# A change to a kernel

A Trainium2 kernel in raw Bass. Each change is traced through the code before it is run; then its result is given, and at the end why.

## The inputs

The reference program's inputs, by name, type and shape:

~~~text
x: float32 [8, 128, 256]
ctx_512: float32 [8, 128, 64]
g_xattn: float32 [2]
g_ffn: float32 [2]
L0_ffn_w_gate_up: float32 [1408, 256]
L0_ffn_w_down: float32 [256, 704]
L1_xattn_Wq: float32 [2048, 256]
L1_xattn_w_kc_q: float32 [16, 128, 192]
L1_xattn_w_kc_kv: float32 [16, 128, 64]
L1_xattn_W_qr: float32 [16, 192, 64]
L1_xattn_W_kr: float32 [16, 64, 64]
L1_xattn_Wo: float32 [256, 2048]
L1_ffn_w_up_q: int32 [1024, 256]
L1_ffn_w_up_scale: float32 [1024, 4]
L1_ffn_b_up: float32 [1024]
L1_ffn_w_up_lora_a: float32 [256, 16]
L1_ffn_w_up_lora_b: float32 [16, 1024]
L1_ffn_w_down_q: int32 [256, 1024]
L1_ffn_w_down_scale: float32 [256, 16]
L1_ffn_b_down: float32 [256]
L1_ffn_w_down_lora_a: float32 [1024, 16]
L1_ffn_w_down_lora_b: float32 [16, 256]
~~~

## The kernel

This version passes the check below. Parts that the changes do not touch are left out, as marked.

~~~python
from contextlib import ExitStack
import concourse.bass as bass
import numpy as np
from concourse import mybir
ACT = mybir.ActivationFunctionType
ALU = mybir.AluOpType
X = mybir.AxisListType.X
F32 = mybir.dt.float32
BF16 = mybir.dt.bfloat16
I32 = mybir.dt.int32
P = 128
NB, S, D = 8, 128, 256
DC = D // P
CTX = 64
LN_EPS = 1e-5
HD, KV, G = 8, 8, 4
KP = KV // 2
# ... lines 18 to 30 left out
H1, DCQ, R = 16, 192, 64
HP = H1 // 2
QT = 4
PT2 = HP // QT
CW = 3 * P
FH = 1024
HC = FH // P
LR = 16
BLK = 64
def stacked_ffn_attention_kernel(nc, x, ctx_kv, g_xattn, g_ffn, w1, w2, wq, kcq, kckv, wqr_t, wkr_t, wo_t,
                                 upq_t, ups_t, b_up, up_a_t, up_b, dnq_t, dns_t, b_dn, dn_a_t, dn_b,
                                 ident_in, cosq, sinq, cosk, sink, out):
    with ExitStack() as stack:
# ... lines 44 to 47 left out
        def sem(name):
            return stack.enter_context(nc.semaphore(name))
        PA = [psum("PA0"), psum("PA1")]
        PB = [psum("PB0"), psum("PB1")]
        PAb = [t[:, :].bitcast(BF16) for t in PA]
        PBb = [t[:, :].bitcast(BF16) for t in PB]
        ident = sb("ident", [P, P])
        ident_b = sb("ident_b", [P, P], BF16)
        onesf = sb("onesf", [P, P])
        ones_b = sb("ones_b", [P, P], BF16)
# ... lines 58 to 61 left out
        tf = sb("tf", [P, 2])
# ... lines 63 to 74 left out
        WD = sb("WD", [P, HC, D])
        b3 = sb("b3", [P, FH + D], BF16)
# ... lines 77 to 84 left out
        qp = area1[:, 3072:4096].rearrange("p (a s) -> p a s", a=HP)
# ... lines 86 to 88 left out
        h2T = area1[:, 8192:9216].rearrange("p (a s) -> p a s", a=HC)
# ... lines 90 to 105 left out
        at0, x1, xh2, xqm, dn0, x2, xh3, x3, xh4, yo = (share() for _ in range(10))
# ... lines 107 to 109 left out
        xT3 = rest[:, 1024:1408].rearrange("p (c s) -> p c s", s=P)
        xT4 = rest[:, 1408:1664].rearrange("p (c s) -> p c s", s=P)
# ... lines 112 to 145 left out
        nm1 = sb("nm1", [P, 8, H1], BF16)
        mT1 = sb("mT1", [3 * H1, P], BF16)
# ... lines 148 to 153 left out
        def many(name, n):
            return [sem(f"{name}{i}") for i in range(n)]
        l_const, l_w1, l_w2, l_small = sem("l_const"), sem("l_w1"), sem("l_w2"), sem("l_small")
        l_heads, l_rope, l_out, l_up, l_dn = many("l_heads", 4), sem("l_rope"), many("l_out", 2), sem("l_up"), sem("l_dn")
        l_x0, l_ctx0, l_ctx1, l_mrow0, l_mrow1, stored = (sem("l_x0"), sem("l_ctx0"), sem("l_ctx1"), sem("l_mrow0"),
                                                          sem("l_mrow1"), sem("stored"))
        pool_setup, dve_setup, gates_ready = sem("pool_setup"), sem("dve_setup"), sem("gates_ready")
        w1q_ready, w2q_ready, diag_ready = sem("w1q_ready"), sem("w2q_ready"), sem("diag_ready")
        ffn0_full, ffn0_taken = sem("ffn0_full"), sem("ffn0_taken")
        fold_full, fold_taken, fold_lora = many("fold_full", 2), many("fold_taken", 2), sem("fold_lora")
        lora_added = sem("lora_added")
        ln_ve, ln_pow = many("ln_ve", 4), many("ln_pow", 4)
        dve_link = sem("dve_link")
        sq_ready = sem("sq_ready")
        k_part, sk_ready, v_ready = many("k_part", 4), sem("sk_ready"), sem("v_ready")
        qT_full, kT_full, qst_ready, kst_ready = sem("qT_full"), sem("kT_full"), sem("qst_ready"), sem("kst_ready")
        s0_full, max0_done = many("s0_full", KP), many("max0_done", KP)
        nm0_ready, mT0_full, mT0_ready = sem("nm0_ready"), sem("mT0_full"), sem("mT0_ready")
        s0T_full, exp0_done = many("s0T_full", KP), many("exp0_done", KP)
        pv0_full, ot_ready, oT_full = sem("pv0_full"), sem("ot_ready"), sem("oT_full")
        x1_ready = sem("x1_ready")
        xq_ready = sem("xq_ready")
        xqT_full, xqT_ready, gate_full, up_full = sem("xqT_full"), sem("xqT_ready"), sem("gate_full"), sem("up_full")
        gs_ready, us_ready, th_ready = sem("gs_ready"), sem("us_ready"), sem("th_ready")
        hq_ready = sem("hq_ready")
        hqT_full, hqT_ready, dn0_full = sem("hqT_full"), sem("hqT_ready"), sem("dn0_full")
        dn0_ready, x2_ready = sem("dn0_ready"), sem("x2_ready")
        kr_part, kr_ready, xh3_ready = many("kr_part", 2), sem("kr_ready"), sem("xh3_ready")
        xT3_full, xT3_ready = sem("xT3_full"), sem("xT3_ready")
        ql_full, qs_ready, qp_full, qp_ready = many("ql_full", QT), many("qs_ready", QT), many("qp_full", QT), many("qp_ready", QT)
        s1_full, max1_done = many("s1_full", 2), many("max1_done", 2)
        nm1_ready, mT1_full, mT1_ready = sem("nm1_ready"), sem("mT1_full"), sem("mT1_ready")
        s1T_full, exp1_done, pv1_full = many("s1T_full", 2), many("exp1_done", 2), many("pv1_full", 2)
# ... lines 187 to 193 stand in the diff
            with eng.Fori(1, NB - 1) as i:
                step(i, True, True)
            step(NB - 1, False, True)
            after()
        def value(eng, n):
            return n if isinstance(n, int) else eng.snap(n)
        def wait(eng, s, n):
            if not (isinstance(n, int) and n <= 0):
                eng.wait_ge(s, n)
# ... lines 203 to 205 left out
        wqrT, wkrT = fold[0][:, 0:HP * CW], fold[0][:, HP * CW:HP * CW + H1 * R]
# ... lines 207 to 215 left out
        def _(sp):
# ... lines 217 to 228 left out
            sp.dma_start(b_in[:, 0:FH], b_up.partition_broadcast(3)).then_inc(l_small, 16)
            sp.dma_start(b_in[:, FH:FH + D], b_dn.partition_broadcast(3)).then_inc(l_small, 16)
# ... lines 231 to 246 left out
            sp.dma_start(upq.rearrange("p (c h) -> p c h", c=DC), upq_t.rearrange("(c p) h -> p c h", p=P)).then_inc(l_up, 16)
# ... lines 248 to 251 left out
            sp.dma_start(dnq.rearrange("p (c d) -> p c d", c=HC), dnq_t.rearrange("(c p) d -> p c d", p=P)).then_inc(l_dn, 16)
# ... lines 253 to 266 left out
            def maxima0(n):
                wait(sp, mT0_ready, value(sp, n + 1))
                for e in range(2):
                    for c in range(3):
                        sp.dma_start(Qst[64 * e + KROWS + c:64 * e + KROWS + c + 1, :, :],
                                     mT0[c * HQ + e * 16:c * HQ + e * 16 + 16, :]).then_inc(l_mrow0, 16)
            def maxima1(n):
                wait(sp, mT1_ready, value(sp, n + 1))
                for c in range(3):
                    sp.dma_start(Mrow[c:c + 1, :, :], mT1[c * H1:(c + 1) * H1, :]).then_inc(l_mrow1, 16)
            def store(n):
                wait(sp, y_ready, value(sp, n + 1))
                sp.dma_start(batch(out, n), yo).then_inc(stored, 16)
            def before():
                load_batch(0)
                maxima0(0)
# ... lines 283 to 295 stand in the diff
            nc.gpsimd.memset(onesf[:], 1.0).then_inc(pool_setup, 1)
            nc.gpsimd.memset(neghalf[:], -0.5).then_inc(pool_setup, 1)
            nc.gpsimd.memset(Sq[:, :, KROWS:64], 0.0).then_inc(pool_setup, 1)
            nc.gpsimd.memset(Sk[:, :, MROWS:64], 0.0).then_inc(pool_setup, 1)
            nc.gpsimd.memset(Sk[:, :, KROWS:MROWS], 1.0).then_inc(pool_setup, 1)
            nc.gpsimd.memset(Vaug[:, :, HD:HD + 1], 1.0).then_inc(pool_setup, 1)
            nc.gpsimd.memset(Vaug[:, :, HD + 1:32], 0.0).then_inc(pool_setup, 1)
            nc.gpsimd.memset(KR[:, 2 * CTX:2 * CTX + 1], 1.0).then_inc(pool_setup, 1)
            nc.gpsimd.memset(b3[:], 0.0).then_inc(pool_setup, 1)
            nc.gpsimd.memset(M[:], 0.0).then_inc(pool_setup, 1)
            pool.wait_ge(l_const, 16 * 7)
            def power(n, v):
                wait(pool, ln_ve[n], v)
                nc.gpsimd.tensor_tensor(rv[n][:, 1:2], rv[n][:, 0:1], neghalf[:], ALU.pow).then_inc(ln_pow[n], 1)
# ... lines 310 to 314 left out
            def keys0(n):
                t, v = value(pool, n), value(pool, n + 1)
                wait(pool, l_ctx0, value(pool, 16 * n + 16))
                wait(pool, kT_full, t)
                nc.gpsimd.tensor_tensor(slots[:, :, :, 0, :], cv.unsqueeze(2).broadcast_to(twice), one2, ALU.mult).then_inc(k_part[0], 1)
# ... lines 320 to 323 left out
                nc.gpsimd.tensor_tensor(slots[:, :, :, 1, :], rk1[:].unsqueeze(2).broadcast_to(twice), one2, ALU.mult).then_inc(k_part[2], 1)
# ... lines 325 to 327 left out
                nc.gpsimd.tensor_tensor(slots[:, :, 0, 2, :], rk2[:], one, ALU.mult).then_inc(sk_ready, 1)
                wait(pool, pv0_full, t)
                nc.gpsimd.tensor_tensor(Vaug[:, :, 0:HD], cv, one, ALU.mult).then_inc(v_ready, 1)
            def keys1(n):
                v = value(pool, n + 1)
                wait(pool, l_ctx1, value(pool, 16 * n + 16))
                nc.gpsimd.tensor_tensor(kt1[:], ctx1[:], ck[:], ALU.mult).then_inc(kr_part[0], 1)
                nc.gpsimd.tensor_tensor(kt2[:, 0:32], ctx1[:, 32:64], sk[:, 0:32], ALU.mult)
                nc.gpsimd.tensor_tensor(kt2[:, 32:64], ctx1[:, 0:32], sk[:, 32:64], ALU.mult).then_inc(kr_part[1], 1)
                wait(pool, kr_part[0], v)
                wait(pool, kr_part[1], v)
                wait(pool, pv1_full[1], value(pool, n))
                nc.gpsimd.tensor_tensor(KR[:, 0:2 * CTX].rearrange("p (a c) -> p a c", a=2),
                                        kt1[:].unsqueeze(1).broadcast_to([P, 2, CTX]),
                                        kt2[:].unsqueeze(1).broadcast_to([P, 2, CTX]), ALU.add).then_inc(kr_ready, 1)
            def before():
                power(0, 1)
                keys0(0)
                power(1, 1)
# ... lines 347 to 362 stand in the diff
            nc.scalar.activation(tx[:], gx[:], ACT.Tanh).then_inc(gates_ready, 1)
            nc.scalar.activation(tf[:], gf[:], ACT.Tanh).then_inc(gates_ready, 1)
            act.wait_ge(gates_ready, 2)
            for c in range(DC):
                act.wait_ge(ffn0_full, 1 + c)
                nc.scalar.copy(W1T[:, c, :], PAb[c][:, 0:FO]).then_inc(ffn0_taken, 1)
            act.wait_ge(ffn0_full, 3)
            nc.scalar.copy(W2T[:, 0:IC - 1, :], PAb[0][:, 0:(IC - 1) * D].rearrange("p (c d) -> p c d", d=D))
            nc.scalar.copy(W2T[0:ILAST, IC - 1, :], PAb[0][0:ILAST, (IC - 1) * D:IC * D]).then_inc(ffn0_taken, 1)
            act.wait_ge(ffn0_full, 4)
            nc.scalar.copy(w1s_b[:, 0:1024], PA[1][:]).then_inc(ffn0_taken, 1)
            act.wait_ge(ffn0_full, 5)
            nc.scalar.copy(w1s_b[:, 1024:FO], PA[0][:, 0:FO - 1024]).then_inc(ffn0_taken, 1)
            act.wait_ge(ffn0_full, 6)
            nc.scalar.activation(w2s_b[:], PA[1][:, 0:D], ACT.Copy, scale=tf[:, 0:1]).then_inc(ffn0_taken, 1)
            for hg in range(4):
                act.wait_ge(fold_full[0], hg + 1)
                nc.scalar.copy(WC[:, 0, hg * 768:(hg + 1) * 768].rearrange("p (h q) -> p h q", h=4),
                               PB[0][:].rearrange("p (h q) -> p h q", h=4)[:, :, 0:DCQ]).then_inc(fold_taken[0], 1)
            act.wait_ge(pool_setup, 11)
            for pg in range(2):
# ... lines 384 to 389 left out
                nc.scalar.copy(dst[64:128, :, 2, :], src[64:128, :, 2, :]).then_inc(fold_taken[0], 1)
            act.wait_ge(fold_full[0], 7)
            nc.scalar.copy(N2[:, 0:4, :], PB[0][:].rearrange("p (a d) -> p a d", a=4)).then_inc(fold_taken[0], 1)
            def stacks0(v):
                wait(act, qT_full, v)
                nc.scalar.copy(Qst, PAb[0][:, 0:2048].rearrange("p (b s) -> p b s", s=P)).then_inc(qst_ready, 1)
                wait(act, kT_full, v)
                nc.scalar.copy(Kst[:], PAb[1][:, 0:KP * P].rearrange("p (b s) -> p b s", s=P)).then_inc(kst_ready, 1)
            def maxima0(v):
                wait(act, mT0_full, v)
                nc.scalar.copy(mT0[:], PAb[0][0:3 * HQ, 0:P]).then_inc(mT0_ready, 1)
            def exp0(v, kp):
                wait(act, s0T_full[kp], v)
                nc.scalar.activation(PT[:, kp, :], PA[(kp + 1) % 2][:], ACT.Exp, scale=SC0).then_inc(exp0_done[kp], 1)
            def outputs0(v):
                wait(act, pv0_full, v)
                nc.scalar.copy(OT, PA[1][:].rearrange("p (k c) -> p k c", k=2)).then_inc(ot_ready, 1)
            def tokens0(v):
                wait(act, xqT_full, v)
                nc.scalar.copy(xqT, PAb[1][:, 0:DC * P].rearrange("p (c s) -> p c s", s=P)).then_inc(xqT_ready, 1)
# ... lines 410 to 412 left out
            def hidden0(v):
                wait(act, hqT_full, v)
                nc.scalar.copy(hqT[:, 0:IC - 1, :], PAb[0][:, 0:(IC - 1) * P].rearrange("p (c s) -> p c s", s=P))
                nc.scalar.copy(hqT[0:ILAST, IC - 1, :], PAb[0][0:ILAST, (IC - 1) * P:IC * P]).then_inc(hqT_ready, 1)
            def tokens1(v):
                wait(act, xT3_full, v)
                nc.scalar.copy(xT3, PB[0][:, 0:3 * P].rearrange("p (c s) -> p c s", s=P)).then_inc(xT3_ready, 1)
            def queries1(v, j):
                wait(act, qp_full[j], v)
                nc.scalar.copy(qp[:, j * PT2:(j + 1) * PT2, :],
# ... lines 423 to 440 stand in the diff
                for kp in range(KP):
                    exp0(1, kp)
                outputs0(1)
                tokens0(1)
                tanh0(1)
# ... lines 446 to 470 stand in the diff
                    tokens0(w)
                contexts1(v)
# ... lines 473 to 479 stand in the diff
            def step(ins):
                setup[0] += 1
                ins.then_inc(dve_setup, 1)
                dve.wait_ge(dve_setup, setup[0])
            def quantise(w_in, wq_out, c, n, ready):
                step(nc.vector.tensor_reduce(c[:, 0, :], w_in, X, ALU.max, apply_absolute_value=True))
                step(nc.vector.tensor_scalar(c[:, 1, :], c[:, 0, :], 1.0 / QMAX, QEPS, ALU.mult, ALU.max))
                step(nc.vector.reciprocal(c[:, 2, :], c[:, 1, :]))
                for k in range(n):
                    ins = nc.vector.tensor_scalar(w_in[:, k, :], w_in[:, k, :], c[:, 2, k:k + 1], MAGIC, ALU.mult, ALU.add)
                step(ins)
                nc.vector.tensor_scalar(wq_out, w_in, MAGIC, None, ALU.subtract).then_inc(ready, 1)
            dve.wait_ge(l_const, 16 * 7)
            step(nc.vector.tensor_copy(ident_b[:], ident[:]))
# ... lines 494 to 497 left out
            for k in range(OC + 2):
                sc = w1c[:, 1, k:k + 1] if k < OC else w2c[:, 1, k - OC:k - OC + 1]
                nc.vector.tensor_scalar(diag[:, k, :], ident[:], sc, None, ALU.mult).then_inc(diag_ready, 1)
            for hg in range(4):
                dve.wait_ge(fold_full[1], hg + 1)
                nc.vector.tensor_copy(WC[:, 1, hg * 768:(hg + 1) * 768].rearrange("p (h q) -> p h q", h=4),
                                      PB[1][:].rearrange("p (h q) -> p h q", h=4)[:, :, 0:DCQ]).then_inc(fold_taken[1], 1)
# ... lines 505 to 513 left out
            for pg in range(2):
                dve.wait_ge(fold_full[1], 5 + pg)
                src = PB[1][:].rearrange("p (a k c) -> p a k c", a=4, k=4)
# ... lines 517 to 522 left out
            nc.vector.tensor_copy(N2[:, 4:8, :], PB[1][:].rearrange("p (a d) -> p a d", a=4)).then_inc(fold_taken[1], 1)
            dve.wait_ge(l_up, 16 * 5)
            step(nc.vector.scalar_tensor_tensor(WU[:].rearrange("p c h -> p (c h)"), upq, -7.5, ups, ALU.add, ALU.mult))
            for c in range(DC):
                dve.wait_ge(fold_lora, 1 + c)
                nc.vector.tensor_tensor(WU[:, c, :], WU[:, c, :], PB[c][:], ALU.add).then_inc(lora_added, 1)
            dve.wait_ge(l_dn, 16 * 3)
            step(nc.vector.scalar_tensor_tensor(WD[:].rearrange("p c d -> p (c d)"), dnq, -7.5, dns, ALU.add, ALU.mult))
            for c in range(2):
                dve.wait_ge(fold_lora, 3 + c)
# ... lines 533 to 538 stand in the diff
                linked[1] += 1
                ins.then_inc(dve_link, 1)
                wait(dve, dve_link, linked[0] + linked[1])
            def normalise(n, v, src, parts):
                y0, ve, a, b, y1 = rv[n][:, 1:2], rv[n][:, 0:1], rv[n][:, 2:3], rv[n][:, 3:4], rv[n][:, 4:5]
# ... lines 544 to 546 left out
                nc.vector.tensor_scalar(ve, mv[n][:, 1:2], LN_EPS, None, ALU.add).then_inc(ln_ve[n], 1)
                wait(dve, ln_pow[n], v)
                link(nc.vector.scalar_tensor_tensor(a, y0, ve, y0, ALU.mult, ALU.mult))
                link(nc.vector.tensor_scalar(b, a, -0.5, 1.5, ALU.mult, ALU.add))
                link(nc.vector.tensor_tensor(y1, y0, b, ALU.mult))
                for dst, part in parts:
                    ins = nc.vector.tensor_scalar(dst, part, mv[n][:, 0:1], y1, ALU.subtract, ALU.mult)
                return ins
            def minus_parts(m_in, nm, r1, r2, ready):
                link(nc.vector.tensor_scalar(nm(0), m_in, -1.0, None, ALU.mult))
                link(nc.vector.scalar_tensor_tensor(r1, m_in, -1.0, nm(0), ALU.mult, ALU.subtract))
# ... lines 558 to 565 left out
            def queries0(v):
                wait(dve, l_x0, value(dve, 16 * v))
# ... lines 568 to 570 left out
                wait(dve, qT_full, value(dve, v - 1))
# ... lines 572 to 576 left out
            def maximum0(v, kp):
                wait(dve, s0_full[kp], v)
                nc.vector.tensor_reduce(mx0[:].rearrange("p (e k g) -> p e k g", e=2, k=KP)[:, :, kp, :],
                                        PA[kp % 2][:].rearrange("p (e g s) -> p e g s", e=2, s=P), X, ALU.max).then_inc(max0_done[kp], 1)
            def maxima0(v):
                for kp in range(KP):
                    wait(dve, max0_done[kp], v)
                minus_parts(mx0[:], lambda c: nm0[:, c, :], mr1[:], mr2[:], nm0_ready)
            def residual0(v):
# ... lines 586 to 595 left out
                nc.vector.tensor_tensor(x1, x0[:], at0, ALU.add).then_inc(x1_ready, 1)
            def tokens0(v):
                wait(dve, x1_ready, v)
                link(normalise(1, v, x1, [(xh2, x1)]))
                scale_of(xh2, qx)
                nc.vector.tensor_scalar(qx[:, 3:4], qx[:, 1:2], 0.5, None, ALU.mult)
                link(nc.vector.tensor_scalar(xqm, xh2, qx[:, 2:3], MAGIC, ALU.mult, ALU.add))
                nc.vector.tensor_scalar(xq, xqm, MAGIC, None, ALU.subtract).then_inc(xq_ready, 1)
            def hidden0(v):
                wait(dve, gate_full, v)
                nc.vector.scalar_tensor_tensor(gs, PA[0][:, 0:FI], qx[:, 1:2], w1s_b[:, 0:FI], ALU.mult, ALU.mult).then_inc(gs_ready, 1)
                wait(dve, up_full, v)
                nc.vector.scalar_tensor_tensor(us, PA[1][:, 0:FI], qx[:, 3:4], w1s_b[:, FI:FO], ALU.mult, ALU.mult).then_inc(us_ready, 1)
# ... lines 609 to 616 left out
            def residual1(v):
                wait(dve, dn0_full, v)
                nc.vector.scalar_tensor_tensor(dn0, PA[1][:, 0:D], qh[:, 1:2], w2s_b[:], ALU.mult, ALU.mult).then_inc(dn0_ready, 1)
                wait(dve, dn0_ready, v)
                nc.vector.tensor_tensor(x2, x1, dn0, ALU.add).then_inc(x2_ready, 1)
                wait(dve, x2_ready, v)
                normalise(2, v, x2, [(xh3, x2)]).then_inc(xh3_ready, 1)
            def rope1(v, j):
                tile = pairs(PB[(j + 1) % 2])
                wait(dve, ql_full[j], v)
                if j >= 2:
                    wait(dve, qp_full[j - 2], v)
                for dst, table in ((QC[j % 2], cq), (QS[j % 2], sq)):
                    ins = nc.vector.tensor_tensor(pairs(dst), tile, table[:].unsqueeze(1).broadcast_to([P, PT2, CW]), ALU.mult)
                ins.then_inc(qs_ready[j], 1)
            def maxima1(v):
                for e in range(2):
                    wait(dve, s1_full[e], v)
                    nc.vector.tensor_reduce(mx1[:, e * HP:(e + 1) * HP], PB[1 - e][:].rearrange("p (h s) -> p h s", s=P),
                                            X, ALU.max).then_inc(max1_done[e], 1)
                for e in range(2):
                    wait(dve, max1_done[e], v)
                minus_parts(mx1[:], lambda c: nm1[:, c, :], mr3[:], mr4[:], nm1_ready)
            def contexts1(v, e):
                o = PB[e][:].rearrange("p (h c) -> p h c", c=P)
                wait(dve, pv1_full[e], v)
                link(nc.vector.reciprocal(rs1[:, e * HP:(e + 1) * HP], o[:, :, CTX]))
                nc.vector.tensor_tensor(cx.rearrange("p (a e) c -> p a e c", e=2)[:, :, e, :], o[:, :, 0:CTX],
                                        rs1[:, e * HP:(e + 1) * HP].unsqueeze(2).broadcast_to([P, HP, CTX]),
                                        ALU.mult).then_inc(cx_ready[e], 1)
# ... lines 647 to 658 stand in the diff
                    maximum0(1, kp)
                maxima0(1)
                residual0(1)
                tokens0(1)
                hidden0(1)
# ... lines 664 to 666 left out
            def step(i, a, f):
                if a and f:
                    first = linked[0]
                    linked[0] = value(dve, first + (i - 1) * LINKS)
                u, v, w = value(dve, i), value(dve, i + 1), value(dve, i + 2)
# ... lines 672 to 685 stand in the diff
                    residual0(w)
                    tokens0(w)
                contexts1(v, 0)
# ... lines 689 to 694 stand in the diff
                if a and f:
                    assert linked[1] == LINKS
# ... lines 697 to 703 stand in the diff
                return nc.tensor.matmul(out_, lhsT, rhs, start=start, stop=stop, skip_group_check=True)
            pe.wait_ge(w1q_ready, 1)
            for c in range(DC):
                for k in range(OC):
                    ins = nc.tensor.transpose(PAb[c][:, k * P:(k + 1) * P], w1q[:, k, c * P:(c + 1) * P], ident_b[:])
# ... lines 709 to 711 left out
            for c in range(IC):
                w = P if c < IC - 1 else ILAST
                for oc in range(2):
                    ins = nc.tensor.transpose(PAb[0][0:w, c * D + oc * P:c * D + (oc + 1) * P],
                                              w2q[:, oc, c * P:c * P + w], ident_b[:])
# ... lines 717 to 770 left out
            def stacks0(v):
# ... lines 772 to 780 left out
                for b in range(KP):
                    ins = nc.tensor.transpose(PAb[1][:, b * P:(b + 1) * P], Sk[:, 2 * b:2 * b + 2, :].rearrange("p h c -> p (h c)"),
                                              ident_b[:])
                ins.then_inc(kT_full, 1)
            def scores0(v, kp):
                if kp == 0:
                    wait(pe, qst_ready, v)
                    wait(pe, kst_ready, v)
                if kp >= 2:
                    wait(pe, max0_done[kp - 2], v)
                for g in range(G):
                    for e in range(2):
                        r = slice(64 * e, 64 * e + KROWS)
                        ins = mm(PA[kp % 2][:, e * 512 + g * P:e * 512 + (g + 1) * P], Qst[r, kp * G + g, :], Kst[r, kp, :])
                ins.then_inc(s0_full[kp], 1)
# ... lines 796 to 802 stand in the diff
                if kp >= 2:
                    wait(pe, exp0_done[kp - 2], v)
                for e in range(2):
                    r = slice(64 * e, 64 * e + MROWS)
                    ins = mm(PA[(kp + 1) % 2][:, e * 512:(e + 1) * 512], Kst[r, kp, :], Qst[r, kp * G:(kp + 1) * G, :])
                ins.then_inc(s0T_full[kp], 1)
            def values0(v):
# ... lines 810 to 812 left out
                for k in range(KV):
                    j = 32 * (k % 4)
                    ins = mm(PA[1][j:j + 32, (k // 4) * 512:(k // 4 + 1) * 512], Vaug[:, k, :], PT[:, k // 2, (k % 2) * 512:(k % 2 + 1) * 512])
                ins.then_inc(pv0_full, 1)
            def outputs0(v):
                wait(pe, ot_ready, v)
                for b in range(8):
                    ins = nc.tensor.transpose(PA[0][:, b * P:(b + 1) * P], OT[:, b // 4, (b % 4) * P:(b % 4 + 1) * P], ident[:])
                ins.then_inc(oT_full, 1)
            def tokens0(v):
                wait(pe, xq_ready, v)
                for c in range(DC):
                    ins = nc.tensor.transpose(PAb[1][:, c * P:(c + 1) * P], xq[:, c * P:(c + 1) * P], ident_b[:])
                ins.then_inc(xqT_full, 1)
            def gate_up0(v):
                wait(pe, xqT_ready, v)
                for half, full in ((0, gate_full), (1, up_full)):
                    for a, b in ((0, 512), (512, FI)):
                        for c in range(DC):
                            ins = mm(PA[half][:, a:b], xqT[:, c, :], W1T[:, c, half * FI + a:half * FI + b], c == 0, c == DC - 1)
                    ins.then_inc(full, 1)
            def hidden0(v):
                wait(pe, hq_ready, v)
                for c in range(IC):
                    w = P if c < IC - 1 else ILAST
                    ins = nc.tensor.transpose(PAb[0][0:w, c * P:(c + 1) * P], hq[:, c * P:c * P + w], ident_b[:])
                ins.then_inc(hqT_full, 1)
            def down0(v):
                wait(pe, hqT_ready, v)
                for c in range(IC):
# ... lines 843 to 863 stand in the diff
                for k in range(PT2 * 3):
                    w0 = (j * PT2 * 3 + k) * P
                    for c in range(DC):
                        ins = mm(tile[:, k * P:(k + 1) * P], WC[:, c, w0:w0 + P], xT3[:, c, :], c == 0, c == DC - 1)
                ins.then_inc(ql_full[j], 1)
            def project1(v, j):
                tile = PB[(j + 1) % 2]
                wait(pe, qs_ready[j], v)
                for a in range(PT2):
                    p = j * PT2 + a
                    o = tile[:, 768 + a * P:768 + (a + 1) * P]
                    for cs, q in enumerate((QC[j % 2], QS[j % 2])):
                        q0 = a * CW
                        mm(o[0:64, :], M[:, cs, p, 0, :], q[:, q0:q0 + P], cs == 0, False)
                        mm(o[64:128, :], M[:, cs, p, 3, :], q[:, q0 + 2 * P:q0 + 3 * P], cs == 0, False)
# ... lines 879 to 897 stand in the diff
                r = slice(64 * e, 64 * e + 64)
                for a in range(2):
                    o = PB[e][:, a * 512:(a + 1) * 512]
                    mm(o, xT3[r, DC, :], qp[r, 4 * a:4 * a + 4, :], True, False)
                    ins = mm(o, ones_b[:], Mrow[:, e * HP + 4 * a:e * HP + 4 * a + 4, :], False, True)
                ins.then_inc(s1T_full[e], 1)
            def values1(v, e):
                wait(pe, exp1_done[e], v)
                for p in range(HP):
                    ins = mm(PB[e][:, p * P:p * P + CTX + 1], P1T[:, e, p * P:(p + 1) * P], KR[:, CTX:2 * CTX + 1])
                ins.then_inc(pv1_full[e], 1)
            def contexts1(v):
                wait(pe, cx_ready[0], v)
                wait(pe, cx_ready[1], v)
                for p in range(HP):
                    ins = nc.tensor.transpose(PB[0][:, p * P:(p + 1) * P], cx[:, 2 * p:2 * p + 2, :].rearrange("p h c -> p (h c)"), ident[:])
                ins.then_inc(cxT_full, 1)
            def outputs1(v):
                wait(pe, cxT_ready, v)
# ... lines 917 to 948 stand in the diff
                gate_up0(1)
                hidden0(1)
# ... lines 951 to 1007 stand in the diff
    f = np.arange(length, dtype=np.float32)[:, None] * inv[None, :]
    return np.repeat(np.sin(f), 2, axis=-1).astype(np.float32), np.repeat(np.cos(f), 2, axis=-1).astype(np.float32)
def rope_constants():
    sin, cos = rope_table(S, DCQ)
    half = DCQ // 2
    partner = np.concatenate([sin[:, half:], -sin[:, :half]], axis=1)
# ... lines 1014 to 1019 left out
def kernel(x, ctx_512, g_xattn, g_ffn, L0_ffn_w_gate_up, L0_ffn_w_down, L1_xattn_Wq, L1_xattn_w_kc_q, L1_xattn_w_kc_kv,
# ... lines 1021 to 1027 left out
    half = DCQ // 2
# ... lines 1029 to 1050 left out
~~~

## The check

Each version is built for the chip and then run in the instruction-level simulator with its race detector on. The run must end, and the outputs must be finite and agree with the reference within bounds. A version can fail by a data race, a semaphore race, a deadlock, NaN or inf, wrong values, a read of memory that it has not written, or a refusal by the build. The simulator fills memory that was never written with NaN and refuses most reads of bytes that still belong to an earlier tile. The race detector takes semaphore waits and drains, with what follows from them, as order. Queue order serves between TensorE's matmuls and transposes, except in the row-tile case below; on another engine it does not order a compute instruction's write after an earlier compute instruction's read, whatever the distance. It also counts as data races, when nothing orders them, two engines on one PSUM bank and 32-partition quadrant, reads included; two matmuls from different row tiles of one tiling mode into one bank and quadrant; and two Pool instructions in which different Q7 cores both read or both write the same 16 partitions, the cores being counted from each operand's start partition. A wait on an engine's compute instruction covers its earlier compute instructions. Most reads of SBUF or PSUM bytes last written under another tensor's name are refused, padding included.

## Change 1, to the kernel above

~~~diff
--- before.py
+++ after.py
@@ -187,7 +187,7 @@
         cx_ready, cxT_full, cxT_ready = many("cx_ready", 2), sem("cxT_full"), sem("cxT_ready")
         o1_full, x3_ready = sem("o1_full"), sem("x3_ready")
         xh4_ready, xT4_full, xT4_ready = sem("xh4_ready"), sem("xT4_full"), sem("xT4_ready")
-        up1_full, h2T_ready, y_full, y_ready = sem("up1_full"), sem("h2T_ready"), sem("y_full"), sem("y_ready")
+        up1_full, h2T_ready, y_full, y_ready = many("up1_full", 2), many("h2T_ready", 2), sem("y_full"), sem("y_ready")
         def schedule(eng, before, step, after):
             before()
             step(0, True, False)
@@ -283,13 +283,12 @@
             def step(i, a, f):
                 if a:
                     load_batch(i + 1)
+                    maxima0(i + 1)
+                maxima1(i)
                 if f:
                     store(i - 1)
-                if a:
-                    maxima0(i + 1)
-                maxima1(i)
             schedule(sp, before, step, lambda: store(NB - 1))
-            sp.wait_ge(stored, 16 * NB)
+            sp.wait_ge(stored, 16 * (NB + 1))
         @block.gpsimd
         def _(pool):
             nc.gpsimd.memset(ones_b[:], 1.0).then_inc(pool_setup, 1)
@@ -347,16 +346,17 @@
                 keys1(0)
                 power(2, 1)
             def step(i, a, f):
-                v, w = value(pool, i + 1), value(pool, i + 2)
+                u, w = value(pool, i), value(pool, i + 2)
                 if a:
                     power(0, w)
                     keys0(i + 1)
+                if f:
+                    power(3, u)
+                if a:
                     power(1, w)
                     keys1(i + 1)
-                power(3, v)
-                if a:
                     power(2, w)
-            schedule(pool, before, step, lambda: None)
+            schedule(pool, before, step, lambda: power(3, NB))
         @block.scalar
         def _(act):
             act.wait_ge(l_const, 16 * 7)
@@ -423,18 +423,21 @@
                                PB[(j + 1) % 2][:, 768:1024].rearrange("p (a s) -> p a s", s=P)).then_inc(qp_ready[j], 1)
             def maxima1(v):
                 wait(act, mT1_full, v)
-                nc.scalar.copy(mT1[:], PBb[1][0:3 * H1, 0:P]).then_inc(mT1_ready, 1)
+                nc.scalar.copy(mT1[:], PBb[0][0:3 * H1, 0:P]).then_inc(mT1_ready, 1)
             def exp1(v, e):
                 wait(act, s1T_full[e], v)
                 nc.scalar.activation(P1T[:, e, :], PB[e][:], ACT.Exp).then_inc(exp1_done[e], 1)
             def contexts1(v):
                 wait(act, cxT_full, v)
                 nc.scalar.copy(cxT, PB[0][:].rearrange("p (a s) -> p a s", s=P)).then_inc(cxT_ready, 1)
-            def ffn1(v):
+            def ffn_tokens1(v):
                 wait(act, xT4_full, v)
-                nc.scalar.copy(xT4, PB[0][:, 0:DC * P].rearrange("p (c s) -> p c s", s=P)).then_inc(xT4_ready, 1)
-                wait(act, up1_full, v)
-                nc.scalar.activation(h2T, PB[1][:].rearrange("p (c s) -> p c s", s=P), ACT.Relu).then_inc(h2T_ready, 1)
+                nc.scalar.copy(xT4, PA[0][:, 512:512 + DC * P].rearrange("p (c s) -> p c s", s=P)).then_inc(xT4_ready, 1)
+            def relu1(v, half):
+                wait(act, up1_full[half], v)
+                nc.scalar.activation(h2T[:, 4 * half:4 * half + 4, :],
+                                     PB[1][:, 512 * half:512 * half + 512].rearrange("p (c s) -> p c s", s=P),
+                                     ACT.Relu).then_inc(h2T_ready[half], 1)
             def before():
                 stacks0(1)
                 maxima0(1)
@@ -446,25 +449,27 @@
                 hidden0(1)
             def step(i, a, f):
                 u, v, w = value(act, i), value(act, i + 1), value(act, i + 2)
-                if f:
-                    ffn1(u)
                 tokens1(v)
                 if a:
                     stacks0(w)
                 queries1(v, 0)
                 queries1(v, 1)
+                queries1(v, 2)
                 if a:
                     maxima0(w)
-                queries1(v, 2)
-                if a:
-                    exp0(w, 0)
-                    exp0(w, 1)
+                if f:
+                    ffn_tokens1(u)
                 queries1(v, 3)
                 if a:
-                    exp0(w, 2)
-                    exp0(w, 3)
+                    for kp in range(KP):
+                        exp0(w, kp)
+                if f:
+                    relu1(u, 0)
+                maxima1(v)
+                if f:
+                    relu1(u, 1)
+                if a:
                     outputs0(w)
-                maxima1(v)
                 exp1(v, 0)
                 exp1(v, 1)
                 if a:
@@ -473,7 +478,11 @@
                 if a:
                     tanh0(w)
                     hidden0(w)
-            schedule(act, before, step, lambda: ffn1(NB))
+            def after():
+                ffn_tokens1(NB)
+                relu1(NB, 0)
+                relu1(NB, 1)
+            schedule(act, before, step, after)
         @block.vector
         def _(dve):
             setup = [0]
@@ -533,6 +542,7 @@
                 half = WD[:, 4 * c:4 * c + 4, :].rearrange("p c d -> p (c d)")
                 nc.vector.tensor_tensor(half, half, PB[c][:], ALU.add).then_inc(lora_added, 1)
             step(nc.vector.memset(Mrow, 0.0))
+            nc.vector.memset(yo, 0.0).then_inc(stored, 16)
             step(nc.vector.memset(nm1[:, 3:8, :], 0.0))
             dve.wait_ge(gates_ready, 2)
             def link(ins):
@@ -647,12 +657,13 @@
             def residual2(v):
                 wait(dve, o1_full, v)
                 nc.vector.scalar_tensor_tensor(x3, PB[1][:, 0:D], tx[:, 1:2], x2, ALU.mult, ALU.add).then_inc(x3_ready, 1)
+            def tokens1(v):
                 wait(dve, x3_ready, v)
                 normalise(3, v, x3, [(xh4, x3)]).then_inc(xh4_ready, 1)
             def result(v):
                 wait(dve, y_full, v)
-                wait(dve, stored, value(dve, 16 * v - 16))
-                nc.vector.scalar_tensor_tensor(yo, PB[0][:, 0:D], tf[:, 1:2], x3, ALU.mult, ALU.add).then_inc(y_ready, 1)
+                wait(dve, stored, value(dve, 16 * v))
+                nc.vector.scalar_tensor_tensor(yo, PA[1][:, 768:768 + D], tf[:, 1:2], x3, ALU.mult, ALU.add).then_inc(y_ready, 1)
             def before():
                 queries0(1)
                 for kp in range(KP):
@@ -672,14 +683,17 @@
                 if a:
                     queries0(w)
                 rope1(v, 0)
+                rope1(v, 1)
+                if a:
+                    maximum0(w, 0)
+                    maximum0(w, 1)
                 if f:
-                    result(u)
-                rope1(v, 1)
-                if a:
-                    for kp in range(KP):
-                        maximum0(w, kp)
+                    tokens1(u)
+                rope1(v, 2)
+                if a:
+                    maximum0(w, 2)
+                    maximum0(w, 3)
                     maxima0(w)
-                rope1(v, 2)
                 rope1(v, 3)
                 maxima1(v)
                 if a:
@@ -689,6 +703,8 @@
                 contexts1(v, 1)
                 if a:
                     hidden0(w)
+                if f:
+                    result(u)
                 residual2(v)
                 if a:
                     residual1(w)
@@ -697,7 +713,10 @@
                     linked[0], linked[1] = first + (NB - 2) * LINKS, 0
                 else:
                     linked[0], linked[1] = linked[0] + linked[1], 0
-            schedule(dve, before, step, lambda: result(NB))
+            def after():
+                tokens1(NB)
+                result(NB)
+            schedule(dve, before, step, after)
         @block.tensor
         def _(pe):
             def mm(out_, lhsT, rhs, start=True, stop=True):
@@ -796,7 +815,9 @@
             def maxima0(v):
                 wait(pe, nm0_ready, v)
                 nc.tensor.transpose(PAb[0][0:3 * HQ, 0:P], nm0[:].rearrange("p c h -> p (c h)"), ident_b[:]).then_inc(mT0_full, 1)
-            def scores0T(v, kp):
+            def scores0T(v, kp, f):
+                if kp == 1 and f:
+                    wait(pe, xT4_ready, value(pe, v - 2))
                 if kp == 0:
                     wait(pe, mT0_ready, v)
                     wait(pe, l_mrow0, value(pe, 96 * v))
@@ -843,21 +864,15 @@
                     w = P if c < IC - 1 else ILAST
                     ins = mm(PA[1][:, 0:D], hqT[0:w, c, :], W2T[0:w, c, :], c == 0, c == IC - 1)
                 ins.then_inc(dn0_full, 1)
-            def tokens1(v, f):
+            def tokens1(v):
                 wait(pe, xh3_ready, v)
                 wait(pe, kr_ready, v)
-                if f:
-                    wait(pe, xT4_ready, value(pe, v - 1))
                 for c in range(DC):
                     nc.tensor.transpose(PB[0][:, c * P:(c + 1) * P], xh3[:, c * P:(c + 1) * P], ident[:])
                 nc.tensor.transpose(PB[0][:, DC * P:(DC + 1) * P], KR[:, 0:P], ident[:]).then_inc(xT3_full, 1)
-            def latent1(v, j, f):
+            def latent1(v, j):
                 if j == 0:
                     wait(pe, xT3_ready, v)
-                    if f:
-                        wait(pe, h2T_ready, value(pe, v - 1))
-                if j == 1 and f:
-                    wait(pe, y_ready, value(pe, v - 1))
                 if j >= 2:
                     wait(pe, qp_ready[j - 2], v)
                 tile = PB[(j + 1) % 2]
@@ -879,19 +894,20 @@
                     for cs, q in enumerate((QC[j % 2], QS[j % 2])):
                         ins = mm(o, M[:, cs, p, 1:3, :].rearrange("p k c -> p (k c)"), q[:, a * CW + P:a * CW + 2 * P], False, cs == 1)
                 ins.then_inc(qp_full[j], 1)
-            def scores1(v):
-                for e in range(2):
-                    r = slice(64 * e, 64 * e + 64)
-                    wait(pe, qp_ready[2 + e], v)
-                    for p in range(HP):
-                        if e == 0 and p == 6:
-                            wait(pe, qp_ready[3], v)
-                        ins = mm(PB[1 - e][:, p * P:(p + 1) * P], qp[r, p, :], xT3[r, DC, :])
-                    ins.then_inc(s1_full[e], 1)
+            def scores1(v, e):
+                r = slice(64 * e, 64 * e + 64)
+                wait(pe, qp_ready[2 + e], v)
+                for p in range(HP):
+                    if e == 0 and p == 6:
+                        wait(pe, qp_ready[3], v)
+                    ins = mm(PB[1 - e][:, p * P:(p + 1) * P], qp[r, p, :], xT3[r, DC, :])
+                ins.then_inc(s1_full[e], 1)
             def maxima1(v):
                 wait(pe, nm1_ready, v)
-                nc.tensor.transpose(PBb[1][:, 0:P], nm1[:].rearrange("p c h -> p (c h)"), ident_b[:]).then_inc(mT1_full, 1)
-            def scores1T(v, e):
+                nc.tensor.transpose(PBb[0][:, 0:P], nm1[:].rearrange("p c h -> p (c h)"), ident_b[:]).then_inc(mT1_full, 1)
+            def scores1T(v, e, f):
+                if e == 1 and f:
+                    wait(pe, h2T_ready[1], value(pe, v - 1))
                 if e == 0:
                     wait(pe, mT1_ready, v)
                     wait(pe, l_mrow1, value(pe, 48 * v))
@@ -917,32 +933,36 @@
                 for p in range(HP):
                     ins = mm(PB[1][:, 0:D], cxT[:, p, :], N2[:, p, :], p == 0, p == HP - 1)
                 ins.then_inc(o1_full, 1)
-            def up1(v):
+            def ffn_tokens1(v):
                 wait(pe, xh4_ready, v)
                 for c in range(DC):
-                    ins = nc.tensor.transpose(PB[0][:, c * P:(c + 1) * P], xh4[:, c * P:(c + 1) * P], ident[:])
+                    ins = nc.tensor.transpose(PA[0][:, 512 + c * P:512 + (c + 1) * P], xh4[:, c * P:(c + 1) * P], ident[:])
                 ins.then_inc(xT4_full, 1)
-                wait(pe, xT4_ready, v)
-                for k in range(HC):
+            def up1(v, half, after_scores):
+                if half == 0:
+                    wait(pe, xT4_ready, v)
+                    if after_scores:
+                        wait(pe, max1_done[0], value(pe, v + 1))
+                for k in range(4 * half, 4 * half + 4):
                     o = PB[1][:, k * P:(k + 1) * P]
                     for c in range(DC):
                         mm(o, WU[:, c, k * P:(k + 1) * P], xT4[:, c, :], c == 0, False)
                     ins = mm(o, b3[:, k * P:(k + 1) * P], ones_b[:], False, True)
-                ins.then_inc(up1_full, 1)
-            def down1(v, after_tokens):
-                wait(pe, h2T_ready, v)
-                if after_tokens:
-                    wait(pe, xT3_ready, value(pe, v + 1))
+                ins.then_inc(up1_full[half], 1)
+            def down1(v):
+                y = PA[1][:, 768:768 + D]
                 for k in range(HC):
-                    mm(PB[0][:, 0:D], h2T[:, k, :], WD[:, k, :], k == 0, False)
-                mm(PB[0][:, 0:D], ones_b[:], b3[:, FH:FH + D], False, True).then_inc(y_full, 1)
+                    if k % 4 == 0:
+                        wait(pe, h2T_ready[k // 4], v)
+                    mm(y, h2T[:, k, :], WD[:, k, :], k == 0, False)
+                mm(y, ones_b[:], b3[:, FH:FH + D], False, True).then_inc(y_full, 1)
             def before():
                 stacks0(1)
                 for kp in range(KP):
                     scores0(1, kp)
                 maxima0(1)
                 for kp in range(KP):
-                    scores0T(1, kp)
+                    scores0T(1, kp, False)
                 values0(1)
                 outputs0(1)
                 tokens0(1)
@@ -951,57 +971,65 @@
                 down0(1)
             def step(i, a, f):
                 u, v, w = value(pe, i), value(pe, i + 1), value(pe, i + 2)
-                if f:
-                    up1(u)
-                tokens1(v, f)
-                latent1(v, 0, f)
+                tokens1(v)
+                latent1(v, 0)
+                latent1(v, 1)
                 if a:
                     stacks0(w)
-                if f:
-                    down1(u, True)
-                latent1(v, 1, f)
+                project1(v, 0)
                 if a:
                     scores0(w, 0)
                     scores0(w, 1)
-                project1(v, 0)
+                latent1(v, 2)
                 if a:
                     scores0(w, 2)
+                project1(v, 1)
+                if a:
                     scores0(w, 3)
-                latent1(v, 2, f)
-                project1(v, 1)
+                latent1(v, 3)
+                project1(v, 2)
                 if a:
                     maxima0(w)
-                latent1(v, 3, f)
-                project1(v, 2)
-                if a:
-                    scores0T(w, 0)
-                    scores0T(w, 1)
+                if f:
+                    ffn_tokens1(u)
                 project1(v, 3)
-                if a:
-                    scores0T(w, 2)
-                    scores0T(w, 3)
-                scores1(v)
+                scores1(v, 0)
+                if a:
+                    scores0T(w, 0, f)
+                    scores0T(w, 1, f)
+                scores1(v, 1)
+                if a:
+                    scores0T(w, 2, f)
+                    scores0T(w, 3, f)
+                if f:
+                    up1(u, 0, True)
+                maxima1(v)
+                if f:
+                    up1(u, 1, True)
                 if a:
                     values0(w)
-                maxima1(v)
+                scores1T(v, 0, f)
                 if a:
                     outputs0(w)
-                scores1T(v, 0)
-                scores1T(v, 1)
-                if a:
-                    tokens0(w)
+                scores1T(v, 1, f)
                 values1(v, 0)
                 values1(v, 1)
                 if a:
+                    tokens0(w)
+                contexts1(v)
+                if a:
                     gate_up0(w)
-                contexts1(v)
+                if f:
+                    down1(u)
                 outputs1(v)
                 if a:
                     hidden0(w)
                     down0(w)
             def after():
-                up1(NB)
-                down1(NB, False)
+                ffn_tokens1(NB)
+                up1(NB, 0, False)
+                up1(NB, 1, False)
+                down1(NB)
             schedule(pe, before, step, after)
 def rope_table(length, dim):
     inv = (1.0 / np.float32(10000.0) ** (np.arange(0, dim, 2, dtype=np.float32) / np.float32(dim))).astype(np.float32)
~~~

### Trace

1. Hunks in order.
 - `up1_full` and `h2T_ready` become pairs.
 - SP: `maxima0`, `maxima1` go before `store`; the final `stored` count is 16*(NB+1).
 - Pool: `power(3, u)` runs one step late, between `keys0` and `power(1, w)`; `power(3, NB)` closes.
 - ACT: `mT1` is read from PBb[0]; `ffn1` splits into `ffn_tokens1` (reads PA[0] 512:768) and `relu1` per half of PB[1]; the step is reordered.
 - DVE: a memset of `yo` increments `stored` by 16; `tokens1` splits from `residual2`; `result` reads PA[1] 768:1024; the step is reordered.
 - PE: `scores0T` kp 1 waits `xT4_ready`; waits leave `tokens1` and `latent1`; `scores1` is split by e; `maxima1` writes PBb[0]; `scores1T` e 1 waits `h2T_ready[1]`; `ffn_tokens1` writes PA[0] 512:768; `up1` goes by halves; `down1` writes PA[1] 768:1024; the step is reordered.

2. `stored`. Can the new count hang or be met by two increments? The memset gives 16. `result(1)` waits 16, then `y_ready` 1, then `store(0)` brings 32, and `result(2)` waits 32. After eight stores the count is 144 = 16*9. Each store follows its `y_ready`, which follows the wait, so 16 can come only from the memset. Whether `yo` overlays a setup operand depends on `share()`, which is left out.

3. PSUM geometry. `nc.scalar.copy(w1s_b[:, 0:1024], PA[1][:])` shows 1024 fp32 columns per tile, hence two 2 KiB banks: columns 0:512 and 512:1024. The four tiles fill the eight banks.

4. Removed waits at the head of the PE step. `tokens1(v)` writes PB0 and `latent1(v, 0)` writes PB1. The last PB1 reader is `residual2` of the step before, which the DVE issues ahead of `residual1(w)`, whose `normalise(2, ...)` increments `xh3_ready`. Waiting on `xh3_ready` covers that read. `latent1(v, 1)` overwrites PB0 only after `xT3_ready`. The dropped `y_ready` wait protected y in PB0, which has moved. Those removals hold.

5. xT4 in PA0 bank 1. For i=1: PE `maxima0(w)` waits `nm0_ready`, which follows all four `max0_done`, so no DVE read of PA0 is open when `ffn_tokens1(1)` writes 512:768. ACT may be copying `mT0` from bank 0, which is a different bank. Then `scores0T(w, 1, f)` writes PA[0] whole; it waits `xT4_ready` at w-2 = 1, and `mT0_ready` came at kp 0. In order.

6. PB1 for `up1`. Half 0 (bank 0) waits `max1_done[0]` at v, the DVE read of PB[1]. Half 1 (bank 1) comes after that same read. `relu1` half 0 reads bank 0 while half 1 fills bank 1. `scores1T` e 1 then waits `h2T_ready[1]` before rewriting PB[1], and ACT's half 0 read is earlier than that increment. `maxima1` puts mT1 in PB0 after `nm1_ready`, and `scores1T` e 0 waits `mT1_ready`. Clean.

7. Cycle check, i=1. DVE: rope 0, 1, maximum0 0, 1, `tokens1(u)`, rope 2, maximum0 2, 3, maxima0, rope 3. PE gives `latent1` 0, 1, stacks, `project1` 0, scores 0, 1, `latent1` 2, scores 2, `project1` 1, scores 3, `latent1` 3, `project1` 2, `maxima0`, `ffn_tokens1`, `project1` 3. Rope 2 needs `latent1` 2, which needs `qp_ready[0]` from `project1` 0: available. `tokens1(u)` needs `power(3, u)`, which Pool reaches after `power(0, w)` and `keys0`; both are fed by earlier work. ACT's `queries1` 2, `maxima0`, `ffn_tokens1`, `queries1` 3 match PE's order. No circle appears in the printed lines.

8. y in PA1. PE issues, in the loop:
 `gate_up0(w)` then `if f: down1(u)`.
 `gate_up0` with half 1 writes `PA[1][:, a:b]` for (0, 512) and (512, FI), so the up projection covers bank 0 and part of bank 1; the second range means FI exceeds 512. The last matmul increments `up_full`.
 DVE `hidden0(w)` then does `wait(dve, up_full, v)` and reads `PA[1][:, 0:FI]` into `us`, finishing with `us_ready`.
 `down1(u)` writes `y = PA[1][:, 768:768 + D]`, columns 768:1024, which is bank 1 of PA1 on all 128 partitions.

 Question: what holds `down1` until the `us` read is over? Its only waits are `wait(pe, h2T_ready[k // 4], v)`. For u=1 both values were reached long before: ACT issues `relu1(u, 1)` ahead of `outputs0(w)`, and PE has itself waited `h2T_ready[1]` in `scores1T(v, 1, f)`. ACT's increment says nothing of a DVE instruction that cannot start until `up_full`, later in PE order. PE waits on neither `us_ready` nor `hq_ready` between `gate_up0` and `down1`; `hidden0(w)`, which waits `hq_ready`, stands after `down1`.

 So, as soon as `up_full` is raised, DVE may read PA1 512:FI while PE runs the nine matmuls of `down1` into the same bank and all four quadrants. Disjoint columns do not help: the Trainium skill's PSUM page states that TensorE writing a bank and quadrant that VectorE reads collides whatever the address, and that the guard must be per bank and quadrant.

9. Is the conflict reached? f and a are both true for i = 1 to 6, so the first loop trip has it. No schedule orders the two: `up_full` precedes the read, while `down1` is ordered only after `gate_up0` and `h2T_ready`. Afterwards things are ordered again: `result(u)` comes after `hidden0(w)` on DVE, and `xh3_ready` of the next step covers the y read before `stacks0` touches PA1. `down0(w)` writes bank 0 after `hqT_ready`, which traces back through `hq` to the `us` read.

10. Weighing. Semaphore counts, the PB moves and the xT4 move close. The unprotected pair is `down1(u)` against `us` in bank 1 of PA1, unordered in the first trip with f and a true. Numerical results would probably stay right in columns, so the expected first failure is the race detector's PSUM bank conflict. The forecast is a data race.

Verdict before the run: it fails with a data race (chance of passing: 4 in 100).

### Result

The version failed with a data race.

~~~text
PsumBankConflict: PSUM bank conflict (core 0): DVE READ(PA1) and the earlier PE WRITE(PA1) both use PSUM bank 3, partitions 0-31, and nothing orders them: the earlier instruction is PE instruction #795 and engine DVE is only synchronized with PE instructions through #786.
Prior Instruction I-2196 :  PE Matmult out=[dt.float32@PA1_set+768:[[1024, 128], [1, 256]]] in=[dt.bfloat16@b3_set+1024:[[1280, 128], [1, 256]], dt.bfloat16@ones_b_set:[[128, 128], [1, 128]]] start_tensor_calc=False stop_tensor_calc=True tile_size=(128, 128) tile_position=(0, 0)  update:S[y_full]++1
Current Instruction I-1106 : DVE TensorScalarPtr wait:S[up_full]>=R[DVE_tmp_882] out=[dt.float32@arena_set+9920:[[26496, 128], [1, 704]]] in=[dt.float32@PA1_set:[[1024, 128], [1, 704]], dt.float32@qx_set+3:[[4, 128], [1, 1]], dt.float32@w1s_b_set+704:[[1408, 128], [1, 704]]] op0=AluOpType.mult reverse0=False op1=AluOpType.mult reverse1=False apply_transpose=False is_tensor_scalar_addr=False is_scalar_tensor_tensor=True is_tensor_tensor_scan=False negate_second_output=False  update:S[us_ready]++1
~~~

## Why change 1 failed

Another version passed the same check. Against the failing version:

~~~diff
--- before.py
+++ after.py
@@ -654,7 +654,9 @@
                 nc.vector.tensor_tensor(cx.rearrange("p (a e) c -> p a e c", e=2)[:, :, e, :], o[:, :, 0:CTX],
                                         rs1[:, e * HP:(e + 1) * HP].unsqueeze(2).broadcast_to([P, HP, CTX]),
                                         ALU.mult).then_inc(cx_ready[e], 1)
-            def residual2(v):
+            def residual2(v, f):
+                if f:
+                    wait(dve, y_ready, value(dve, v - 1))
                 wait(dve, o1_full, v)
                 nc.vector.scalar_tensor_tensor(x3, PB[1][:, 0:D], tx[:, 1:2], x2, ALU.mult, ALU.add).then_inc(x3_ready, 1)
             def tokens1(v):
@@ -663,7 +665,7 @@
             def result(v):
                 wait(dve, y_full, v)
                 wait(dve, stored, value(dve, 16 * v))
-                nc.vector.scalar_tensor_tensor(yo, PA[1][:, 768:768 + D], tf[:, 1:2], x3, ALU.mult, ALU.add).then_inc(y_ready, 1)
+                nc.vector.scalar_tensor_tensor(yo, PB[1][:, 512:512 + D], tf[:, 1:2], x3, ALU.mult, ALU.add).then_inc(y_ready, 1)
             def before():
                 queries0(1)
                 for kp in range(KP):
@@ -705,7 +707,7 @@
                     hidden0(w)
                 if f:
                     result(u)
-                residual2(v)
+                residual2(v, f)
                 if a:
                     residual1(w)
                 if a and f:
@@ -950,10 +952,10 @@
                     ins = mm(o, b3[:, k * P:(k + 1) * P], ones_b[:], False, True)
                 ins.then_inc(up1_full[half], 1)
             def down1(v):
-                y = PA[1][:, 768:768 + D]
+                y = PB[1][:, 512:512 + D]
+                wait(pe, h2T_ready[0], v)
+                wait(pe, h2T_ready[1], v)
                 for k in range(HC):
-                    if k % 4 == 0:
-                        wait(pe, h2T_ready[k // 4], v)
                     mm(y, h2T[:, k, :], WD[:, k, :], k == 0, False)
                 mm(y, ones_b[:], b3[:, FH:FH + D], False, True).then_inc(y_full, 1)
             def before():
~~~

`gate_up0(w)` ends with `PA[1][:, 512:FI]` and raises `up_full`. `down1(u)` follows on PE and writes `PA[1][:, 768:768 + D]`, while the DVE `us` instruction, started by `up_full`, reads `PA[1][:, 0:FI]`. The message shows FI = 704, so 512:704 and 768:1024 share PA1's second bank, bank 3 of the message.

`down1` waits only on `h2T_ready`, raised long before; `us_ready` and `hq_ready` do not hold it. The numbers agree: DVE knows PE through #786, and the eight h2T matmuls plus the bias matmul end at #795.

The original wrote y to `PB[0][:, 0:D]`, so PA1 was never shared this way.

The repair puts y in `PB[1][:, 512:512 + D]`. In the loop its earlier reader, DVE `contexts1`, is covered by PE's `cx_ready` waits, and `outputs1` and `residual2` use columns 0:256, the other bank; in `after`, where ACT's `relu1` half 1 reads that bank, the `h2T_ready` waits now ahead of the matmuls cover it. This cures the fault.

The deciding rule, bank and quadrant whatever the columns, stands in the Trainium skill's PSUM page and the message. That page measures wrong reads and error 1004 for such overlap, so a chip would be harmed whenever the two coincide.

The trace in hindsight. Step 8 decided it, with the right pair and bank.

Step 9's "Afterwards things are ordered again" is too wide. `result` also reads `x3`, which `residual2` of the next batch writes. In the passing kernel `result(u)` stood before `rope1(v, 1)` on DVE, and PE's `qs_ready[1]` wait, carried on by `o1_full`, already put that read first. In the failing version `result(u)` stands just before `residual2(v)` on DVE, and `o1_full` does not follow `y_ready`: by the check's rule a second, likely race (not run). The passing version has `wait(dve, y_ready, value(dve, v - 1))` in `residual2`.

Step 10's "The unprotected pair" thus omits `x3`. Step 2 left the `yo` overlay open on unprinted lines; the pass settles it for the simulator.

To carry over. When a PSUM result moves to spare columns of another tile, find every engine still reading that bank and quadrant, and the wait that ends the read. When an instruction is moved in its engine's order, list every operand of it, SBUF inputs such as `x3` included, that the old place protected.
